# A change to a kernel

A Trainium2 kernel in Tile. Each change is traced through the code before it is run; then its result is given, and at the end why.

## The inputs

From the reference program:

~~~python
kernel_name = 'mk_adj_resnorm_d4_adj_128_351ec7'
~~~

The reference program's inputs, by name, type and shape:

~~~text
x: float32 [4096, 128]
adj: float32 [4096, 4096]
L0_gnn_W: float32 [128, 128]
L0_gnn_a: float32 [256, 1]
L1_gnn_W0: float32 [3, 128, 256]
L1_gnn_b0: float32 [256]
L1_gnn_W1: float32 [3, 256, 128]
L1_gnn_b1: float32 [128]
L2_gnn_weight: float32 [128, 128]
L2_gnn_att_src: float32 [1, 4, 32]
L2_gnn_att_dst: float32 [1, 4, 32]
L2_gnn_bias: float32 [128]
L3_gnn_W_self: float32 [128, 128]
L3_gnn_W_neigh: float32 [128, 128]
~~~

## The kernel

This version passes the check below. Parts that the changes do not touch are left out, as marked.

~~~python
from collections import deque
from contextlib import ExitStack
import numpy as np
import concourse.bass as bass
import concourse.tile as tile
from concourse import mybir
from concourse.masks import make_identity
from concourse._compat import with_exitstack
F32 = mybir.dt.float32
BF16 = mybir.dt.bfloat16
I32 = mybir.dt.int32
AF = mybir.ActivationFunctionType
ALU = mybir.AluOpType
AX = mybir.AxisListType
PSUM = bass.MemoryType.PSUM
P = 128
IB = 512
TB = IB // P
WB = 2 * IB
OWN, OWN4 = 704, 576
LN_EPS = 1e-5
ALPHA = 0.2
E_MAX = 60.0
GAP = 64.0
@with_exitstack
def adj_resnorm_d4(ctx: ExitStack, tc: tile.TileContext, x_in, xT_in, adj, adjT, w0g, w0gT, a0, w1a, b1a,
                   w1b, b1b, w2, w2T, att_src, att_dst, b2, w3s, w3n, out):
    nc = tc.nc
    N, F = x_in.shape
    NT = N // P
    NB = N // IB
    NW = N // WB
    HID = w1a.shape[2]
    HH = HID // P
    H = att_src.shape[1]
    FO = F // H
    const = ctx.enter_context(tc.tile_pool(name="const", bufs=1))
    state = ctx.enter_context(tc.tile_pool(name="state", bufs=1))
    small = ctx.enter_context(tc.tile_pool(name="small", bufs=3))
    def load_const(src, shape, name):
        t = const.tile(shape, F32, name=name)
        nc.scalar.dma_start(t, src)
        return t
    x = state.tile([P, NT, F], F32, name="x")
    xT = state.tile([P, N], F32, name="xT")
# ... lines 46 to 50 left out
    B1A, B1B, W2 = [const.tile(shape, F32, name=name) for name, shape in (("B1A", [P, HH]), ("B1B", [P, 1]), ("W2", [P, F]))]
    ATS, ATD, B2R = [const.tile(shape, F32, name=name) for name, shape in (("ATS", [P, 1]), ("ATD", [P, 1]), ("B2R", [P, F]))]
    W2S = const.tile([P, F + H], F32, name="W2S")
    W3 = const.tile([P, 2, F], F32, name="W3")
    ident = const.tile([P, P], F32, name="ident")
    make_identity(nc, ident)
    eps = const.tile([P, 1], F32, name="eps")
    nc.vector.memset(eps, LN_EPS)
    ones = const.tile([P, 1], F32, name="ones")
    nc.vector.memset(ones, 1.0)
    rdeg = const.tile([P, NT], F32, name="rdeg")
    mv = const.tile([P, NT, 2], F32, name="mv")
    es = const.tile([P, NT, H], F32, name="es")
    cs = const.tile([P, NT, H], F32, name="cs")
    deg = const.tile([P, NT, NW + 1], F32, name="deg")
    flag = const.tile([1, 1], I32, name="flag")
    WD = const.tile([P, 96], F32, name="WD")
    selD = const.tile([96, H, P], BF16, name="selD")
    def later_inputs():
        for t, src in ((B1A, b1a), (B1B, b1b), (W2, w2), (ATS, att_src.rearrange("o h f -> (h f) o")),
                       (ATD, att_dst.rearrange("o h f -> (h f) o")), (B2R, b2.to_broadcast([P, F])), (W2S[:, 0:F], w2T),
                       (W3[:, 0, :], w3n), (W3[:, 1, :], w3s)):
            tc.keep_in_program_order(nc.sync.dma_start(t, src))
    def later_constants(psum, name):
        with tc.tile_pool(name="setup", bufs=1) as pool:
            att = pool.tile([P, 2, H], F32, name="att")
            nc.vector.memset(att, 0.0)
            for h in range(H):
                hp = slice(h * FO, (h + 1) * FO)
                for s, v in enumerate((ATS, ATD)):
                    tc.keep_in_program_order(nc.vector.tensor_copy(att[hp, s, h:h + 1], v[hp, :]))
            nc.vector.memset(WD, 0.0)
            pw = psum.tile([P, 2, H], F32, name=name)
            nc.tensor.matmul(pw, W2, att.rearrange("p s h -> p (s h)"), start=True, stop=True)
            nc.vector.tensor_copy(W2S[:, F:F + H], pw[:, 0, :])
            for part in range(3):
                nc.vector.tensor_copy(WD[:, 32 * part:32 * part + H], pw[:, 1, :])
            rows = pool.tile([96, H], F32, name="rows")
            nc.vector.tensor_reduce(rows, ident[0:96, :].rearrange("p (q c) -> p c q", q=4)[:, 0:H, 0:3], AX.X, ALU.add)
            nc.vector.tensor_copy(selD, rows[:, :, None].to_broadcast([96, H, P]))
            tc.keep_in_program_order(nc.vector.tensor_tensor(W3[:, 1, :], W3[:, 1, :], ident, ALU.add))
            mean = pool.tile([P, P], F32, name="mean")
            nc.vector.memset(mean, 1.0 / F)
            pw = psum.tile([P, 2 * F], F32, name=name)
            nc.tensor.matmul(pw, mean, W3.rearrange("p s f -> p (s f)"), start=True, stop=True)
            nc.vector.tensor_sub(W3.rearrange("p s f -> p (s f)"), W3.rearrange("p s f -> p (s f)"), pw)
    def chunk(pool, src, ib, c, name="chunk"):
        t = pool.tile([P, TB, IB], F32, name=name)
        nc.sync.dma_start(t, src[ib, c])
        return t
    def transpose4(pool, name, src):
        p = pool.tile([P, TB, P], F32, name=name)
        for k in range(TB):
            nc.tensor.transpose(p[:, k, :], src(k), ident)
        return p
    def stats(r, t):
        st = small.tile([P, 6], F32, name="st")
        nc.vector.bn_stats(st, r)
        nc.vector.bn_aggr(mv[:, t, :], st)
    def normalize(r, ts):
        s = small.tile([P, len(ts)], F32, name="rstd")
        nc.scalar.activation(s, mv[:, ts[0]:ts[-1] + 1, 1], AF.Sqrt, bias=eps)
        nc.vector.reciprocal(s, s)
        for k, t in enumerate(ts):
            nc.vector.tensor_scalar(r[:, k, :], r[:, k, :], mv[:, t, 0:1], s[:, k:k + 1],
                                    op0=ALU.subtract, op1=ALU.mult)
    def normalize_x(g, pool, name):
        normalize(x[:, g * TB:(g + 1) * TB, :], range(g * TB, (g + 1) * TB))
        p = transpose4(pool, name, lambda k: x[:, g * TB + k, :])
        nc.scalar.copy(xT[:, g * IB:(g + 1) * IB], p.rearrange("p k i -> p (k i)"))
    def layer0_general(ps_acc, ps_tr, ps_mm):
        nc.scalar.dma_start(xT, xT_in)
        nc.scalar.dma_start(x, x_in.rearrange("(t p) f -> p t f", p=P))
        with tc.tile_pool(name="g0", bufs=1) as l0:
            hw = state.tile([P, NT, F], F32, name="hw", tag="v")
            ep = l0.tile([P, N], F32, name="ep")
            em = l0.tile([P, N], F32, name="em")
            with tc.tile_pool(name="g0a", bufs=2) as l0a, tc.tile_pool(name="g0ld", bufs=4) as ld:
                u = l0a.tile([P, NT, 2], F32, name="u", bufs=1)
                for g in range(NB):
                    blk = slice(g * IB, (g + 1) * IB)
                    pT = ps_acc.tile([P, IB], F32, name="pacc")
                    nc.tensor.matmul(pT, W0, xT[:, blk], start=True, stop=True)
                    hwT = l0a.tile([P, IB], F32, name="hwT")
                    nc.scalar.copy(hwT, pT)
                    pn = ps_mm.tile([P, TB, F], F32, name="pmm")
                    for k in range(TB):
                        nc.tensor.matmul(pn[:, k, :], xT[:, g * IB + k * P:g * IB + (k + 1) * P], W0,
                                         start=True, stop=True)
                    nc.vector.tensor_copy(hw[:, g * TB:(g + 1) * TB, :], pn)
                    pu = ps_tr.tile([P, TB, 2], F32, name="ptr")
                    for k in range(TB):
                        nc.tensor.matmul(pu[:, k, :], hwT[:, k * P:(k + 1) * P], A0, start=True, stop=True)
                    nc.vector.tensor_copy(u[:, g * TB:(g + 1) * TB, :], pu)
                up = l0a.tile([P, NT, 2, 3], BF16, name="up", bufs=1)
                un = l0a.tile([P, NT, 2, 3], BF16, name="un", bufs=1)
# ... lines 147 to 152 left out
                sel = l0a.tile([6, 2, P], F32, name="sel", bufs=1)
                nc.vector.memset(sel, 0.0)
                nc.vector.memset(sel[0:3, 0, :], 1.0)
                nc.vector.tensor_scalar(sel[:, 1, :], sel[:, 0, :], -1.0, 1.0, op0=ALU.mult, op1=ALU.add)
                for ib in range(NB):
                    pe = ps_acc.tile([6, IB], F32, name="pacc")
                    for c in range(NB):
                        a = chunk(ld, adjT, ib, c)
                        pos = l0a.tile([P, TB, IB], BF16, name="pos")
                        neg = l0a.tile([P, TB, IB], BF16, name="neg")
                        nc.vector.tensor_scalar(pos, a, 0.0, None, op0=ALU.is_gt)
                        nc.vector.tensor_scalar(neg, a, 0.0, None, op0=ALU.is_lt)
                        for k in range(TB):
                            jt = c * TB + k
                            nc.tensor.matmul(pe, up[:, jt].rearrange("p s t -> p (s t)"), pos[:, k, :],
                                             start=jt == 0, stop=False)
                            nc.tensor.matmul(pe, un[:, jt].rearrange("p s t -> p (s t)"), neg[:, k, :],
                                             start=False, stop=jt == NT - 1)
                    parts = l0a.tile([6, IB], F32, name="parts")
                    nc.scalar.copy(parts, pe)
                    for s, e in ((0, ep), (1, em)):
                        pb = ps_mm.tile([P, IB], F32, name="pmm")
                        nc.tensor.matmul(pb, sel[:, s, :], parts, start=True, stop=True)
                        blk = e[:, ib * IB:(ib + 1) * IB]
                        nc.scalar.copy(blk, pb)
                        nc.vector.scalar_tensor_tensor(blk, blk, ALPHA, blk, op0=ALU.mult, op1=ALU.max)
                lo = l0a.tile([P, 2], F32, name="lo", bufs=1)
                nc.vector.tensor_reduce(lo[:, 0:1], ep, AX.X, ALU.min)
                nc.vector.tensor_reduce(lo[:, 1:2], em, AX.X, ALU.min)
                nc.vector.tensor_tensor(lo[:, 0:1], lo[:, 0:1], lo[:, 1:2], ALU.min)
                for e in (ep, em):
                    nc.vector.tensor_scalar(e, e, lo[:, 0:1], GAP, op0=ALU.subtract, op1=ALU.add)
            with tc.tile_pool(name="g0r", bufs=2) as l0r:
                for t in range(NT):
                    a = l0r.tile([P, N], F32, name="arow")
                    nc.sync.dma_start(a.rearrange("p (w i) -> p w i", w=NW), adj[:, t // 2, :, t % 2, :].rearrange("w p i -> p w i"))
                    s = l0r.tile([P, N], F32, name="s")
                    m = small.tile([P, 1], F32, name="m")
                    mq = small.tile([P, 4], F32, name="mq")
                    nc.vector.scalar_tensor_tensor(s, a, 0.0, ep, op0=ALU.is_gt, op1=ALU.mult)
                    for h in range(4):
                        q = slice(h * N // 4, (h + 1) * N // 4)
                        sn = l0r.tile([P, N // 4], F32, name="sn")
                        nc.vector.scalar_tensor_tensor(sn, a[:, q], 0.0, em[:, q], op0=ALU.is_lt, op1=ALU.mult)
                        nc.vector.tensor_tensor_reduce(s[:, q], s[:, q], sn, 1.0, 0.0, ALU.add, ALU.max,
                                                       accum_out=mq[:, h:h + 1])
                    nc.vector.tensor_reduce(m, mq, AX.X, ALU.max)
                    nc.vector.tensor_scalar_mul(m, m, -1.0)
                    z = small.tile([P, 1], F32, name="zr")
# ... lines 202 to 204 left out
                    gT = l0r.tile([P, NT, P], F32, name="gT", bufs=1)
                    po = ps_acc.tile([P, F], F32, name="pacc")
# ... lines 207 to 209 left out
                    for jt in range(NT):
                        nc.tensor.matmul(po, gT[:, jt, :], hw[:, jt, :], start=jt == 0, stop=jt == NT - 1)
                    nc.vector.scalar_tensor_tensor(x[:, t, :], po, z, x[:, t, :], op0=ALU.mult, op1=ALU.add)
                    stats(x[:, t, :], t)
            for g in range(NB):
                normalize_x(g, ps_tr, "ptr")
    def layer0(ld, ps_acc, ps_tr, ps_mm):
        with tc.tile_pool(name="l0", bufs=1) as l0, tc.tile_pool(name="l0w", bufs=2) as l0w, \
                tc.tile_pool(name="l0k", bufs=3) as l0k, \
                tc.tile_pool(name="ps_den", bufs=2, space=PSUM) as ps_den:
            hw = state.tile([P, NT, F], F32, name="hw", tag="v")
            numT = state.tile([P, N], F32, name="numT", tag="yn")
            edges = xT
            u = l0.tile([P, NT, 2], F32, name="u")
            both = l0.tile([P, NT, 32], BF16, name="both")
            xp = l0.tile([P, NT, 32], BF16, name="xp")
            e = l0.tile([P, NT], F32, name="e")
            xe = l0.tile([P, NT], F32, name="xe")
            den = l0.tile([P, NT], F32, name="den")
            bad = l0.tile([P, NB * NB + 2], F32, name="bad")
            sel = l0.tile([P, 2], F32, name="sel")
            nc.vector.memset(both, 0.0)
            nc.vector.memset(xp, 0.0)
            for col in range(2):
                nc.vector.tensor_reduce(sel[:, col:col + 1],
                                        ident.rearrange("p (q c) -> p q c", q=4)[:, :, 3 * col:3 * col + 3],
                                        AX.XY, ALU.add)
            def split3(dst, col, v):
                for part in range(3):
                    nc.vector.tensor_copy(dst[:, :, col + part], v)
                    if part < 2:
                        nc.vector.tensor_sub(v, v, dst[:, :, col + part])
            def masks(a, pinned=False):
                pos = l0w.tile([P, TB, IB], BF16, name="pos", bufs=5)
                r = nc.vector.tensor_scalar(pos, a, 0.0, None, op0=ALU.is_gt)
                if pinned:
                    tc.keep_in_program_order(r)
                return pos
            nought = l0.tile([P, P], BF16, name="nought")
            nc.vector.memset(nought, 0.0)
            def keep_busy(moving, n):
                idle = ps_tr.tile([P, IB], F32, name="ptr")
                for k in range(n):
                    nc.tensor.matmul(idle, nought, moving(k), start=True, stop=True)
            keep_busy(lambda k: xp.rearrange("p t c -> p (t c)")[:, 0:IB], 28)
            WA = l0.tile([P, F + 4], F32, name="WA")
            nc.vector.memset(WA[:, F + 2:F + 4], 0.0)
            pw = ps_mm.tile([P, 2], F32, name="pmm")
            nc.tensor.matmul(pw, W0T, A0, start=True, stop=True)
            nc.vector.tensor_copy(WA[:, 0:F], W0)
            nc.vector.tensor_copy(WA[:, F:F + 2], pw)
            begun = []
            for g in range(NB):
                for half in range(2):
                    two = slice(g * TB + 2 * half, g * TB + 2 * half + 2)
                    pn = ps_mm.tile([P, 2, F + 4], F32, name="pmm")
                    for k in range(2):
                        t = g * TB + 2 * half + k
                        nc.tensor.matmul(pn[:, k, :], xT[:, t * P:(t + 1) * P], WA, start=True, stop=True)
                    nc.vector.tensor_copy(u[:, two, :], pn[:, :, F:F + 2])
                    nc.vector.tensor_copy(hw[:, two, :], pn[:, :, 0:F])
                if g % 2:
                    a = chunk(ld, adjT, 0, 3 + g // 2)
                    begun.append((a, masks(a, True)))
                if g % 4 == 3:
                    half = slice((g - 3) * TB, (g + 1) * TB)
                    split3(both[:, half, :], 0, u[:, half, 0])
            def count_bad(a, n):
                junk = l0w.tile([P, TB, IB], mybir.dt.float8e4, name="junk", bufs=1)
                nc.scalar.activation(junk, a, AF.Relu, scale=-1.0, accum_out=bad[:, n:n + 1], saturate=False)
            ordered = []
            def in_order(r):
                if ordered:
                    if ordered[-1] is not None:
                        tc.add_manual_dep(r.ins, ordered[-1].ins.name, mybir.DependencyInfo(
                            mybir.DependencyClass.NoSync, mybir.DependencyReason.DATA), reason="in_order")
                    ordered.append(r)
            def edge_sums(pe, pos, j, wgt, first, last):
                for k in range(TB):
                    in_order(nc.tensor.matmul(pe[32 * k:32 * k + 32, :], wgt[:, j * TB + k, :], pos[:, k, :],
                                              start=first, stop=last))
            def columns(parts):
                pc = ps_tr.tile([P, TB, 2], F32, name="ptr")
                for k in range(TB):
                    nc.tensor.matmul(pc[:, k, :], parts[:, k * P:(k + 1) * P], sel, start=True, stop=True)
                return pc
            def product(p, j, a, first, last):
                for k in range(TB):
                    in_order(nc.tensor.matmul(p, hw[:, j * TB + k, :], a[:, k, :], start=first and k == 0,
                                              stop=last and k == TB - 1))
            def diagonal_sums(i, p, pe, a, pos):
                edge_sums(pe, pos, i, xp, True, True)
                nc.scalar.copy(edges[:, i * IB:(i + 1) * IB], pe)
            def diagonal_product(i, p, pe, a, pos):
                product(p, i, a, i == 0, True)
                nc.scalar.copy(numT[:, i * IB:(i + 1) * IB], p)
            def add(i, p, pe):
                for acc, part in ((numT, p), (edges, pe)):
                    blk = acc[:, i * IB:(i + 1) * IB]
                    nc.vector.tensor_add(blk, part, blk)
            def above_sums(i, kept):
                pe = ps_mm.tile([P, IB], F32, name="pmm")
                for n, (j, a) in enumerate(kept):
                    edge_sums(pe, masks(a), j, xp, n == 0, n == len(kept) - 1)
                blk = edges[:, i * IB:(i + 1) * IB]
                nc.vector.tensor_add(blk, pe, blk)
            def above_products(i, kept):
                p = ps_acc.tile([P, IB], F32, name="pacc")
                for n, (j, a) in enumerate(kept):
                    product(p, j, a, n == 0, n == len(kept) - 1)
                blk = numT[:, i * IB:(i + 1) * IB]
                nc.vector.tensor_add(blk, p, blk)
            def scores(i, pe):
                tb = slice(i * TB, (i + 1) * TB)
                parts = l0w.tile([P, IB], F32, name="parts", bufs=1)
                (nc.vector.tensor_copy if i < 4 else nc.scalar.copy)(parts, pe)
                sums = columns(parts)
                nc.vector.tensor_copy(e[:, tb], sums[:, :, 0])
                nc.vector.tensor_copy(den[:, tb], sums[:, :, 1])
                nc.vector.scalar_tensor_tensor(e[:, tb], e[:, tb], ALPHA, e[:, tb], op0=ALU.mult, op1=ALU.max)
                nc.vector.tensor_scalar(xe[:, tb], e[:, tb], -E_MAX, E_MAX, op0=ALU.max, op1=ALU.min)
                nc.scalar.activation(xe[:, tb], xe[:, tb], AF.Exp)
                nc.vector.tensor_mul(hw[:, tb, :], hw[:, tb, :], xe[:, tb][:, :, None].to_broadcast([P, TB, F]))
                split3(xp[:, tb, :], 3, xe[:, tb])
                nc.vector.tensor_copy(both[:, tb, 3:6], xp[:, tb, 3:6])
            rest = None
            kept = {}
            for i in range(3):
                p = None
                pe = ps_den.tile([P, IB], F32, name="pden")
                order = [*range(i + 3, NB), *range(i - 1), i + 1, i + 2, *range(max(i - 1, 0), i + 1)]
                kept[i], known = [], []
                for n, j in enumerate(order):
# ... lines 343 to 355 left out
                    count_bad(a, i * NB + n)
                    if n == 1 and rest:
                        diagonal_product(*rest)
                        diagonal_sums(*rest)
                    if n == 2 and i == 2:
                        above_sums(0, kept[0][:1])
                        above_products(0, kept[0][:1])
                    if j <= i and p is None and n > 0:
                        p = ps_acc.tile([P, IB], F32, name="pacc")
                    if j < i:
                        known.append((j, a))
                    while n > 0 and known:
                        j, a = known.pop(0)
                        product(p, j, a, j == 0, False)
                scores(i, pe)
                rest = (i, p, pe, own, pos)
            kept[0] = kept[0][1:]
            waiting = []
            ordered.append(None)
            for i in range(3, NB):
                if i == 4:
# ... lines 377 to 379 left out
                pe = ps_den.tile([P, IB], F32, name="pden")
                p = None
                def sums_of(i, j, pe, first, last, pool=None, name="chunk"):
                    a = chunk(pool or ld, adjT, i, j, name)
                    pos = masks(a)
                    edge_sums(pe, pos, j, both, first, last)
                    count_bad(a, i * NB + j)
                    return j, a, pos
                last_sums = i == NB - 1
                groups = [first[:2], first[2:4], [*first[4:], i - 1, i]]
                if len(groups[2]) > 3:
                    groups = [first[:3], first[3:5], [*first[5:], i - 1, i]]
                for g, group in enumerate(groups):
                    if g == 0 and waiting:
                        for n, j in enumerate(waiting):
                            kept[i - 1].append(sums_of(i - 1, j, rest[2], False, n == len(waiting) - 1, l0k, f"keep{j - i + 1}")[:2])
                        scores(i - 1, rest[2])
                    got = [sums_of(i, j, pe, j == first[0], last_sums and j == i) for j in group]
                    if g == 1:
                        diagonal_sums(*rest)
                        above_sums(i - 3, kept[i - 3])
                        diagonal_product(*rest)
                    if g == 0:
                        p = ps_acc.tile([P, IB], F32, name="pacc")
                    for n, (j, a, pos) in enumerate(got):
                        if j < i:
                            product(p, j, a, j == 0, False)
                        if g == 1 and n == 0:
                            above_products(i - 3, kept.pop(i - 3))
                    if g == 2:
                        rest = (i, p, pe, got[-1][1], got[-1][2])
                waiting = list(range(i + 1, min(i + 3, NB)))
                if i == 5:
                    later_inputs()
                if i == 7:
                    later_constants(ps_mm, "pmm")
            scores(NB - 1, rest[2])
            last = NB * NB
            nc.vector.tensor_reduce(bad[:, last:last + 1], e, AX.X, ALU.max)
            nc.vector.tensor_scalar(bad[:, last:last + 1], bad[:, last:last + 1], E_MAX, None, op0=ALU.is_gt)
            nc.vector.tensor_reduce(bad[:, last + 1:last + 2], e, AX.X, ALU.min)
            nc.vector.tensor_scalar(bad[:, last + 1:last + 2], bad[:, last + 1:last + 2], -E_MAX, None, op0=ALU.is_lt)
            def finish(i):
                tb = slice(i * TB, (i + 1) * TB)
                nc.vector.tensor_add(den[:, tb], columns(edges[:, i * IB:(i + 1) * IB])[:, :, 1], den[:, tb])
                z = small.tile([P, TB], F32, name="z")
                nc.vector.tensor_scalar_max(z, den[:, tb], 1e-27)
                nc.vector.reciprocal(z, z)
                nc.vector.scalar_tensor_tensor(z, den[:, tb], 0.0, z, op0=ALU.is_gt, op1=ALU.mult)
                q = transpose4(ps_tr, "ptr", lambda k: numT[:, (i * TB + k) * P:(i * TB + k + 1) * P])
                for k in range(TB):
                    t = i * TB + k
                    nc.vector.scalar_tensor_tensor(x[:, t, :], q[:, k, :], z[:, k:k + 1], x[:, t, :],
                                                   op0=ALU.mult, op1=ALU.add)
                    stats(x[:, t, :], t)
                normalize_x(i, ps_tr, "ptr")
# ... lines 436 to 438 left out
            for g in range(0, len(again), 3):
                got = []
                for i, j in again[g:g + 3]:
                    a = chunk(ld, adjT, i, j)
                    if j == i + 3:
                        rows[i] = ps_den.tile([P, IB], F32, name="pden"), None
                    edge_sums(rows[i][0], masks(a), j, xp, j == i + 3, j == NB - 1)
                    got.append((i, j, a))
                if g == 3:
                    diagonal_sums(*rest)
                if g in (6, 9):
                    above_sums(NB - 5 + g // 3, kept[NB - 5 + g // 3])
                for i, j, a in got:
                    if j == i + 3:
                        rows[i] = rows[i][0], ps_acc.tile([P, IB], F32, name="pacc")
                    product(rows[i][1], j, a, j == i + 3, j == NB - 1)
                    if j == NB - 1:
                        add(i, rows[i][1], rows[i][0])
                        todo.append(i)
                    elif todo:
                        finished.append(todo.pop(0))
                        finish(finished[-1])
                if g == 3:
                    diagonal_product(*rest)
                    todo.append(NB - 1)
                if g in (6, 9):
                    above_products(NB - 5 + g // 3, kept[NB - 5 + g // 3])
                    todo.append(NB - 5 + g // 3)
            for i in todo:
                finish(i)
                finished.append(i)
            total = small.tile([P, 2], F32, name="total")
            nc.vector.tensor_reduce(total[:, 0:1], bad, AX.X, ALU.add)
            nc.vector.tensor_scalar(total[:, 1:2], total[:, 0:1], 0.0, None, op0=ALU.not_equal)
            pb = ps_mm.tile([1, 2], F32, name="pmm")
            nc.tensor.matmul(pb, ones, total, start=True, stop=True)
            nc.vector.tensor_copy(flag, pb[:, 1:2])
        return finished
    def network(usual):
        with ExitStack() as whole:
            enter = lambda **kw: whole.enter_context(tc.tile_pool(reuse_waits="tile", **kw))
            with ExitStack() as first, ExitStack() as l1h_pool:
                ps_acc, ps_tr, ps_mm = [first.enter_context(tc.tile_pool(name=n, bufs=2, space=PSUM, reuse_waits="tile"))
                                        for n in ("ps_acc", "ps_tr", "ps_mm")]
# ... lines 483 to 488 left out
                dv = state.tile([96, N], BF16, name="dv")
                l1w = l1h_pool.enter_context(tc.tile_pool(name="l1w", bufs=2, reuse_waits="tile"))
                l1h = l1h_pool.enter_context(tc.tile_pool(name="l1h", bufs=1, reuse_waits="tile"))
                W1A = l1h.tile([P, 3, HID], F32, name="W1A")
                nc.scalar.dma_start(W1A, w1a.rearrange("k p f -> p k f"))
                W1B = l1h.tile([P, 3 * HH, F], F32, name="W1B")
                nc.scalar.dma_start(W1B, w1b.rearrange("k (h p) f -> p (k h) f", p=P))
                def elu(dst, p, bias):
                    r = l1w.tile([P, IB], F32, name="elu_r")
                    n = l1w.tile([P, IB], F32, name="elu_n")
                    nc.scalar.activation(r, p, AF.Relu, bias=bias)
                    nc.vector.tensor_scalar(n, p, bias, 0.0, op0=ALU.add, op1=ALU.min)
                    nc.scalar.activation(n, n, AF.Exp)
                    nc.vector.scalar_tensor_tensor(dst, n, -1.0, r, op0=ALU.add, op1=ALU.add)
                def propagate(stationary, order=range(NB), beside=None):
                    for ib in range(NB):
                        p = ps_acc.tile([P, IB], F32, name="pacc")
                        for n, c in enumerate(order):
                            a = chunk(ld, adjT, ib, c)
                            for k in range(TB):
                                nc.tensor.matmul(p, stationary(c * TB + k), a[:, k, :], start=n == 0 and k == 0,
                                                 stop=n == NB - 1 and k == TB - 1)
                            if beside and n == 0:
                                beside(p, ib)
                        yield ib, slice(ib * IB, (ib + 1) * IB), p
                t1 = state.tile([P, NT, F], F32, name="t1", tag="yn")
                t1T = l1h.tile([P, N], F32, name="t1T")
                hT = l1h.tile([P, HH, N], F32, name="hT")
                wd = l1h.tile([P, HH, F], F32, name="wd")
                nc.vector.tensor_sub(wd, W1B[:, 0:HH, :], W1B[:, 2 * HH:3 * HH, :])
                w2x = l1h.tile([P, HH, F], F32, name="w2x")
# ... lines 520 to 524 left out
                v = state.tile([P, NT, F], F32, name="v")
                for ib, blk, p in propagate(lambda jt: t1[:, jt, :]):
                    t2T = l1w.tile([P, IB], F32, name="t2T")
                    nc.vector.scalar_tensor_tensor(t2T, p, 2.0, xT[:, blk], op0=ALU.mult, op1=ALU.subtract)
                    for hh in range(HH):
                        ph = ps_mm.tile([P, IB], F32, name="pmm")
                        for k, r in enumerate((xT[:, blk], t1T[:, blk], t2T)):
                            nc.tensor.matmul(ph, W1A[:, k, hh * P:(hh + 1) * P], r, start=k == 0, stop=k == 2)
                        elu(hT[:, hh, blk], ph, B1A[:, hh:hh + 1])
                    q = ps_tr.tile([P, TB, F], F32, name="ptr")
                    for k in range(TB):
                        for hh in range(HH):
                            nc.tensor.matmul(q[:, k, :], hT[:, hh, (ib * TB + k) * P:(ib * TB + k + 1) * P],
                                             w2x[:, hh, :], start=hh == 0, stop=hh == HH - 1)
                    nc.vector.tensor_copy(v[:, ib * TB:(ib + 1) * TB, :], q)
                w = state.tile([P, NT, F], F32, name="w", tag="yn")
                h0T = xT
                def times_w1(p, ib):
                    for hh in range(HH):
                        nc.tensor.matmul(p, W1B[:, HH + hh, :], hT[:, hh, ib * IB:(ib + 1) * IB], start=False, stop=False)
                for ib, blk, p in propagate(lambda jt: v[:, jt, :], beside=times_w1):
                    lvT = l1w.tile([P, IB], F32, name="t2T")
# ... lines 547 to 549 left out
                    ph = ps_mm.tile([P, IB], F32, name="pmm")
                    for hh in range(HH):
                        nc.tensor.matmul(ph, wd[:, hh, :], hT[:, hh, blk], start=hh == 0, stop=hh == HH - 1)
                    nc.scalar.copy(h0T[:, blk], ph)
            ps_nd = enter(name="ps_nd", bufs=1, space=PSUM)
# ... lines 555 to 557 left out
            hc = state.tile([P, NT, H, FO], F32, name="hc", tag="v")
            y = xT.rearrange("p (t f) -> p t f", f=F)
            first_sums = ExitStack()
            ps_first = first_sums.enter_context(tc.tile_pool(name="ps_first", bufs=1, space=PSUM, reuse_waits="tile"))
            l2w = enter(name="l2w", bufs=1)
            def block_end(ib, p):
                blk = slice(ib * IB, (ib + 1) * IB)
                tb = slice(ib * TB, (ib + 1) * TB)
                oT = l2w.tile([P, IB], F32, name="oT", tag="z")
                rn = l2w.tile([P, 2, IB], F32, name="rn", tag="nd")
                r, n = rn[:, 0, :], rn[:, 1, :]
                nc.vector.tensor_add(oT, p, h0T[:, blk])
                nc.vector.tensor_scalar(n, oT, B1B, 0.0, op0=ALU.add, op1=ALU.min)
                nc.scalar.activation(n, n, AF.Exp)
                nc.scalar.activation(r, oT, AF.Relu, bias=B1B)
# ... lines 573 to 579 left out
                s = small.tile([P, TB], F32, name="rstd")
                m = small.tile([P, TB], F32, name="mean")
# ... lines 582 to 591 left out
                nc.scalar.activation(m[:, 0:1], m[:, 0:1], AF.Exp, scale=0.0)
                nc.gpsimd.tensor_tensor(x[:, tb, :], x[:, tb, :], B2R[:, None, :].to_broadcast([P, TB, F]), ALU.add)
                for half in range(2):
                    two = slice(ib * TB + 2 * half, ib * TB + 2 * half + 2)
                    pn = ps_x.tile([P, 2, F + H], F32, name="px")
                    for k in range(2):
                        t = ib * TB + 2 * half + k
                        nc.tensor.matmul(pn[:, k, :], xT[:, t * P:(t + 1) * P], W2S, start=True, stop=True)
                    yield
                    nc.scalar.activation(cs[:, two, :], pn[:, :, F:F + H], AF.Exp, scale=0.2)
                    nc.scalar.activation(es[:, two, :], pn[:, :, F:F + H], AF.Exp, scale=0.8)
                    for k in range(2):
                        t = ib * TB + 2 * half + k
                        nc.vector.tensor_mul(hc[:, t], pn[:, k, 0:F].rearrange("p (h f) -> p h f", f=FO),
                                             cs[:, t, :][:, :, None].to_broadcast([P, H, FO]))
                ended.append(ib)
            def block_targets(ib):
                blk = slice(ib * IB, (ib + 1) * IB)
                pd = ps_x.tile([96, IB], F32, name="px")
                nc.tensor.matmul(pd, WD, xT[:, blk], start=True, stop=True)
                yield
                nc.scalar.activation(pd, pd, AF.Exp, scale=-0.8)
# ... lines 614 to 620 left out
            def weights(nt, head, den):
                return cs[:, nt, head:head + 1].to_broadcast([P, FO]) if den else hc[:, nt, head, :]
            class Pass:
                def __init__(self, blocks, heads):
                    self.blocks, self.heads = blocks, heads
                    self.parts = [(h, b) for h in heads for b in blocks]
                    self.wide = len(blocks) == 2
                    self.mp, self.half = blocks[0] // 2, blocks[0] % 2
                    self.D, self.made = None, 0
                    self.sums = ps_nd
                def load(self, nt):
                    if self.wide:
                        if nt % 2 == 0:
                            self.a2 = ld.tile([P, 2, WB], F32, name="chunk")
                            nc.sync.dma_start(self.a2, adj[self.mp, nt // 2])
                        a = self.a2[:, nt % 2, :]
                        ap = ps_a[nt % len(ps_a)].tile([P, WB], F32, name="a")
                    else:
                        if nt % 4 == 0:
                            self.a2 = ld.tile([P, 2, WB], F32, name="chunk").rearrange("p r (t i) -> p r t i", t=2)
                            for r in range(2):
                                nc.sync.dma_start(self.a2[:, r], adj[self.mp, nt // 2 + r, :, :, self.half * IB:(self.half + 1) * IB])
                        if nt % 2 == 0:
                            self.ap2 = ps_a[nt // 2 % 2].tile([P, WB], F32, name="a").rearrange("p (t i) -> p t i", t=2)
# ... lines 645 to 651 left out
                def targets(self, parts=range(4)):
                    if self.D is None:
                        self.D = l2w.tile([P, 4, IB], F32, name="D", bufs=2)
                    size = 2 if self is passes[2] else 1
                    for some in (parts[i:i + size] for i in range(0, len(parts), size)):
                        ds = []
                        for q, (pool, name) in zip(some, ((ps_x, "px"), (ps_p, "pp"))):
                            head, block = self.parts[q]
                            ds.append(pool.tile([P, IB], F32, name=name))
                            nc.tensor.matmul(ds[-1], selD[:, head, :], dv[:, block * IB:(block + 1) * IB], start=True, stop=True)
                        yield
                        for q, d in zip(some, ds):
                            nc.scalar.copy(self.D[:, q, :], d)
                            self.made += 1
                def step(self, nt, a, ap):
                    assert self.made == 4
                    tau = l2w.tile([P, 4, IB], F32, name="tau", bufs=4)
                    tau2 = l2w.tile([P, 4, IB], F32, name="tau2", bufs=4)
                    n = 2 if self.wide else 1
                    flat = lambda t: t.rearrange("p q i -> p (q i)")
                    for q in range(0, 4, n):
                        head = self.parts[q][0]
                        nc.vector.scalar_tensor_tensor(flat(tau[:, q:q + n]), flat(self.D[:, q:q + n]),
                                                       es[:, nt, head:head + 1], ap, op0=ALU.max, op1=ALU.mult)
                    if self.wide:
                        t, t2 = flat(tau), flat(tau2)
# ... lines 678 to 681 left out
                    else:
                        own = OWN4 // 2
                        rep = lambda v, q: v[:, None, :].to_broadcast([P, q, v.shape[1]])
                        nc.vector.tensor_tensor(tau2[:, 0:2, 0:own], tau[:, 0:2, 0:own], rep(ap[:, 0:own], 2), ALU.mult)
                        nc.gpsimd.tensor_tensor(tau2[:, 0:2, own:IB], tau[:, 0:2, own:IB], rep(a[:, own:IB], 2), ALU.mult)
                        nc.gpsimd.tensor_tensor(tau2[:, 2:4, :], tau[:, 2:4, :], rep(a, 2), ALU.mult)
                    return tau, tau2
                def product(self, is_den, nt, r):
                    if nt == 0 and is_den:
                        self.den = self.sums.tile([P, IB], F32, name="den")
                    elif nt == 0:
                        self.num = self.sums.tile([P, IB], F32, name="num")
                    acc = self.den if is_den else self.num
                    for q, (head, _) in enumerate(self.parts):
                        nc.tensor.matmul(acc[32 * q:32 * q + 32, :], weights(nt, head, is_den), r[:, q, :],
                                         start=nt == 0, stop=nt == NT - 1)
                    if nt == NT - 1:
                        if is_den:
                            self.nd = (acc3[:, 0:WB].rearrange("p (q i) -> p q i", q=2) if self is passes[1]
                                       else l2w.tile([P, 2, IB], F32, name="nd"))
                        nc.scalar.copy(self.nd[:, int(is_den), :], acc)
                def finish(self):
                    more = (ps_p, "pp") if self in passes[0:2] else (ps_nd, "den") if self is passes[-1] else None
                    turn = lambda pool, name, i: transpose4(pool, name, lambda k: self.nd[:, i, k * P:(k + 1) * P])
                    q = turn(ps_x, "px", 1)
                    if more:
                        qn = turn(*more, 0)
                    yield
                    rd = small.tile([P, TB, 4], F32, name="rd")
                    nc.vector.reciprocal(rd, q.rearrange("p k (g f) -> p k g f", f=FO)[:, :, :, 0])
                    if not more:
                        qn = turn(ps_x, "px", 0)
                        yield
                    z = l2w.tile([P, TB, 4, FO], F32, name="z")
                    nc.vector.tensor_mul(z.rearrange("p k q f -> p (k q) f"), qn.rearrange("p k (g f) -> p (k g) f", f=FO),
                                         rd.rearrange("p k g -> p (k g)")[:, :, None].to_broadcast([P, TB * 4, FO]))
                    n, f = len(self.blocks), slice(self.heads[0] * FO, (self.heads[-1] + 1) * FO)
                    for i, b in enumerate(self.blocks):
                        xb = x[:, b * TB:(b + 1) * TB, f].rearrange("p k (h f) -> p k h f", f=FO)
                        eng = nc.vector if self is passes[-1] else nc.gpsimd
                        eng.tensor_tensor(xb, z.rearrange("p k (h b) f -> p k h b f", b=n)[:, :, :, i, :], xb, ALU.add)
                    yield
            def layer3_blocks(blocks):
                yield
                s = small.tile([P, 2 * TB], F32, name="rstd2")
                for j, b in enumerate(blocks):
                    q = transpose4(ps_x, "px", lambda k: x[:, b * TB + k, :])
                    yield
                    xb = l2w.tile([P, TB, P], F32, name="xb", tag="z")
# ... lines 731 to 738 left out
                    for half in range(2):
                        pool, name = ((ps_nd, "den") if final else (ps_p, "pp") if blocks[0] == 0 else (ps_x, "px"))
                        q = (pool if half else ps_x).tile([P, 2, 2, F], F32, name=name if half else "px")
                        for k in range(2):
                            nc.tensor.matmul(q[:, k].rearrange("p s f -> p (s f)"), xb[:, 2 * half + k, :],
                                             W3.rearrange("p s f -> p (s f)"), start=True, stop=True)
                        qs.append((half, q))
                        if half == 0 and (final or blocks[0] == 0):
# ... lines 747 to 757 left out
            def layer3_product(blocks):
                first, last = blocks[0] == 0, blocks[-1] == NB - 1
                done = None
                for ib in range(NB):
                    parts = 2 if last and ib == NB - 1 else 1
                    n = IB // parts
                    for lo in range(0, IB, n):
                        blk = slice(ib * IB + lo, ib * IB + lo + n)
                        p = (ps_nd.tile([P, n], F32, name="num") if last and (ib + lo // n) % 2 else
                             ps_p.tile([P, n], F32, name="pp"))
                        for c in blocks:
                            if lo == 0:
                                a = chunk(ld, adjT, ib, c)
                            for k in range(TB):
                                end = c == blocks[-1] and k == TB - 1
                                nc.tensor.matmul(p, y[:, c * TB + k, :], a[:, k, lo:lo + n], start=c == blocks[0] and k == 0,
                                                 stop=end)
                                if done and k == 1:
                                    layer3_out(done)
                                    done = None
                                yield end
                        if first:
                            nc.scalar.copy(acc3[:, blk], p)
                        else:
                            nc.vector.tensor_add(acc3[:, blk], p, acc3[:, blk])
                        if last:
                            done = range((ib * IB + lo) // P, (ib * IB + lo + n) // P)
                        yield True
                if done:
                    layer3_out(done)
            def layer3_out(ts):
                q = ps_x.tile([P, len(ts), P], F32, name="px")
                o = l2w.tile([P, len(ts), F], F32, name="o", tag="tau", bufs=4)
                for k, t in enumerate(ts):
                    nc.tensor.transpose(q[:, k, :], acc3[:, t * P:(t + 1) * P], ident)
                for k, t in enumerate(ts):
                    nc.vector.scalar_tensor_tensor(o[:, k, :], q[:, k, :], rdeg[:, t:t + 1], x[:, t, :],
                                                   op0=ALU.mult, op1=ALU.add)
                    stats(o[:, k, :], t)
                s = small.tile([P, len(ts)], F32, name="rstd")
                m = small.tile([P, len(ts)], F32, name="mean")
# ... lines 799 to 809 left out
            acc3 = state.tile([P, N], F32, name="acc3", tag="yn")
            with tc.manual_schedule(engines={mybir.EngineType.PE, mybir.EngineType.DVE, mybir.EngineType.Activation,
# ... lines 812 to 821 left out
                todo += [(p, nt) for p in passes[2:] for nt in range(NT)]
                ahead = None
                def one(queue):
                    while queue:
                        r = next(queue[0], None)
                        if r is not None or queue[0].gi_frame is not None:
                            return r
                        queue.popleft()
                    return True
                def start_product(blocks):
                    pieces.append(layer3_product(blocks))
                    return
                    yield
                def load():
                    nonlocal ahead
                    if todo and todo[0][0] is not passes[1]:
                        ahead = todo[0][0].load(todo[0][1])
                def step():
                    this, nt = todo.popleft()
                    assert nt // TB in ended
                    tau, tau2 = this.step(nt, *ahead)
                    behind.append((this, nt, tau, tau2))
                    if nt == NT - 1 and this is passes[0]:
                        chains.append(passes[2].targets())
# ... lines 846 to 860 left out
                def products():
                    if len(behind) > 2:
                        this, nt, _, tau2 = behind.popleft()
                        num(this, nt, tau2)
                    this, nt, tau, tau2 = behind.popleft()
                    this.product(True, nt, tau)
                    num(this, nt, tau2)
                    this, nt, tau, _ = behind[0]
                    this.product(True, nt, tau)
                for ib in range(NB):
                    early = ib == 1
                    p = ps_nd.tile([P, IB], F32, name="num") if early else ps_p.tile([P, IB], F32, name="pp")
# ... lines 873 to 938 left out
def kernel(x, adj, L0_gnn_W, L0_gnn_a, L1_gnn_W0, L1_gnn_b0, L1_gnn_W1, L1_gnn_b1, L2_gnn_weight,
# ... lines 940 to 943 left out
    def blocks(v, rows, cols):
        return v.reshape(v.shape[0] // rows, rows // P, P, v.shape[1] // cols, cols).transpose(3, 0, 2, 1, 4)
# ... lines 946 to 955 left out
    for name, value in host.items():
        v = np.ascontiguousarray(value)
        arrays[f"in_{name}"] = v
        args.append(nc.dram_tensor(f"in_{name}", v.shape, mybir.dt.from_np(v.dtype), kind="ExternalInput").ap())
    args.append(nc.dram_tensor("out_0", x.shape, mybir.dt.from_np(x.dtype), kind="ExternalOutput").ap())
# ... lines 961 to 965 left out
~~~

## The check

Each version is built for the chip and then run in the instruction-level simulator with its race detector on. The run must end, and the outputs must be finite and agree with the reference within bounds. A version can fail by a data race, a semaphore race, a deadlock, NaN or inf, wrong values, a read of memory that it has not written, or a refusal by the build. The simulator fills memory that was never written with NaN and refuses most reads of bytes that still belong to an earlier tile. Tile gives a tile its slot at its first write; tiles of one tag take their slots in the order in which the code first writes them, while other ready work may be reordered; a deadlock over slots is found when the kernel is built.

## Change 1, to the kernel above

~~~diff
--- before.py
+++ after.py
@@ -291,7 +291,7 @@
             def columns(parts):
                 pc = ps_tr.tile([P, TB, 2], F32, name="ptr")
                 for k in range(TB):
-                    nc.tensor.matmul(pc[:, k, :], parts[:, k * P:(k + 1) * P], sel, start=True, stop=True)
+                    in_order(nc.tensor.matmul(pc[:, k, :], parts[:, k * P:(k + 1) * P], sel, start=True, stop=True))
                 return pc
             def product(p, j, a, first, last):
                 for k in range(TB):
@@ -393,7 +393,6 @@
                     if g == 0 and waiting:
                         for n, j in enumerate(waiting):
                             kept[i - 1].append(sums_of(i - 1, j, rest[2], False, n == len(waiting) - 1, l0k, f"keep{j - i + 1}")[:2])
-                        scores(i - 1, rest[2])
                     got = [sums_of(i, j, pe, j == first[0], last_sums and j == i) for j in group]
                     if g == 1:
                         diagonal_sums(*rest)
@@ -404,6 +403,8 @@
                     for n, (j, a, pos) in enumerate(got):
                         if j < i:
                             product(p, j, a, j == 0, False)
+                        if g == 0 and n == 0 and waiting:
+                            scores(i - 1, rest[2])
                         if g == 1 and n == 0:
                             above_products(i - 3, kept.pop(i - 3))
                     if g == 2:
@@ -413,12 +414,6 @@
                     later_inputs()
                 if i == 7:
                     later_constants(ps_mm, "pmm")
-            scores(NB - 1, rest[2])
-            last = NB * NB
-            nc.vector.tensor_reduce(bad[:, last:last + 1], e, AX.X, ALU.max)
-            nc.vector.tensor_scalar(bad[:, last:last + 1], bad[:, last:last + 1], E_MAX, None, op0=ALU.is_gt)
-            nc.vector.tensor_reduce(bad[:, last + 1:last + 2], e, AX.X, ALU.min)
-            nc.vector.tensor_scalar(bad[:, last + 1:last + 2], bad[:, last + 1:last + 2], -E_MAX, None, op0=ALU.is_lt)
             def finish(i):
                 tb = slice(i * TB, (i + 1) * TB)
                 nc.vector.tensor_add(den[:, tb], columns(edges[:, i * IB:(i + 1) * IB])[:, :, 1], den[:, tb])
@@ -452,6 +447,8 @@
                     if j == i + 3:
                         rows[i] = rows[i][0], ps_acc.tile([P, IB], F32, name="pacc")
                     product(rows[i][1], j, a, j == i + 3, j == NB - 1)
+                    if j == 3:
+                        scores(NB - 1, rest[2])
                     if j == NB - 1:
                         add(i, rows[i][1], rows[i][0])
                         todo.append(i)
@@ -467,6 +464,11 @@
             for i in todo:
                 finish(i)
                 finished.append(i)
+            last = NB * NB
+            nc.vector.tensor_reduce(bad[:, last:last + 1], e, AX.X, ALU.max)
+            nc.vector.tensor_scalar(bad[:, last:last + 1], bad[:, last:last + 1], E_MAX, None, op0=ALU.is_gt)
+            nc.vector.tensor_reduce(bad[:, last + 1:last + 2], e, AX.X, ALU.min)
+            nc.vector.tensor_scalar(bad[:, last + 1:last + 2], bad[:, last + 1:last + 2], -E_MAX, None, op0=ALU.is_lt)
             total = small.tile([P, 2], F32, name="total")
             nc.vector.tensor_reduce(total[:, 0:1], bad, AX.X, ALU.add)
             nc.vector.tensor_scalar(total[:, 1:2], total[:, 0:1], 0.0, None, op0=ALU.not_equal)
~~~

### Trace

1. The hunks, in order.
 - `columns`: its four matmuls into a `ptr` tile (ps_tr, 2 slots) go through `in_order`.
 - Main loop: `scores(i - 1, rest[2])` leaves its place before group 0's `sums_of`.
 - It returns after the first `got` entry of group 0, under `g == 0 and n == 0 and waiting`.
 - After the loop, `scores(NB - 1, rest[2])` and four `bad` column operations go.
 - Second sweep: `scores(NB - 1, rest[2])` is called after the product with `j == 3`.
 - The four `bad` operations return after the last `finish`, before `total`.

2. Does the new chaining close a cycle? `in_order` acts only when `ordered` is non-empty, so `scores(0..2)` are unchanged; after `ordered.append(None)` the first entry gets no edge. In `scores(3)` the columns matmuls need `parts`, copied from `rest[2]`. Its last edge sums come from the `waiting` calls, earlier in the chain. The `ptr` slots depend on DVE reads or on `finish` transposes of earlier data. Those transposes are not chained, and need no later product. Nothing points forward.

3. Is `scores(i - 1)` still ahead of every consumer? It writes e, den, xe, hw, xp and `both` for block i-1. Take NB = 8 as a trial size. Trip i=4: `first` presumably holds blocks 7, 0, 1 and 2, in an order that is not printed, since its definition is left out. Block 3 is named explicitly in group 2 through `i - 1`. Group 0 edge sums then use `both` of other blocks. Group 1's `diagonal_sums(*rest)` and `diagonal_product(*rest)` need xp and hw of block 3, and follow. At i=7, `above_sums(4, kept[4])` needs xp of 5 and 6, both written by then.

4. Can `waiting` or `rest` be wrong at the new call? At i=3 `waiting` is empty, and scores(2) was called in the first loop. At i=4 it is [4,5]; at i=7 it is [7]. It is reassigned only after all groups, while `rest` changes only at g == 2. Group 0 is non-empty, so the n == 0 trip runs once.

5. Do the slots hold? `rest[2]` and the current `pe` are both ps_den tiles; `rest[2]` already had to live until group 1's `diagonal_sums`, so its lifetime does not grow. `parts` has one slot, filled and drained within each scores. The open accumulations, in ps_acc and ps_den tiles, and the columns output sit in different pools, and PSUM is padded to a bank, so columns' `first_mm` clears another bank's bits only, as the Trainium skill describes the zero region.

6. Second sweep: `again` is defined in left-out lines. Its users show j starting at i+3 and ending at NB-1, so `j == 3` can only be (0, 3), met once. If row 0 comes first, group g=0 uses blocks 3, 4, 5 of xp and hw, scored earlier. The first read of block NB-1 is at g == 3 at the soonest, in `diagonal_sums(*rest)` or an edge sum with j = NB-1. scores(NB-1) precedes it. A row-0-late order would break this, but no printed line shows such an order.

7. Is `rest[2]` complete and still alive at (0,3)? Its last edge sum has `last_sums and j == i`, issued in the last trip. `rows[0]` takes a ps_den slot before scores(NB-1); the tile from row NB-2 was last read in that trip's group 1, so one slot is free. `rest[2]` is later used at g == 3 by `diagonal_sums`, unchanged. A scan of the pden count with NB = 8 shows row 1 starting inside group g=3, before that call, which would want a third slot if the tile of `rows[0]` were still held; that count is the same before the change, in code that passes, so it does not count against the change (NB = 10 gives row 0 seven entries and removes it).

8. Does `finish` suffer? Its `columns` reads `edges` for row i, complete after `add` or `diagonal_sums`/`above_sums`, all earlier. It then precedes `normalize_x`, which overwrites that xT block; Tile tracks that write after read.

9. The `bad` columns: `e` is filled for every block by scores, with scores(NB-1) in the first sweep group. Both extra columns are written before `tensor_reduce(total[:, 0:1], bad, ...)`. `finish` touches neither `e` nor `bad`.

10. Weighing: the riskiest new access is the block NB-1 read of xp in `diagonal_sums(*rest)`, closed by the call at `j == 3` preceding `if g == 3` work. The remaining doubt is the hidden `again` order. No fault follows from the printed lines; a pass is forecast.

Verdict before the run: it passes the check (chance of passing: 83 in 100).

### Result

The version passed the check. It also gave the right result on a Trainium2 chip.

## Why change 1 passed

A near version read memory that it had not written, or went out of bounds:

~~~text
RuntimeError: Attempt to read data for sbuf tensor e_134 (id: 35) accessed memory that's partially uninitialized
~~~

From that version to this one:

~~~diff
--- before.py
+++ after.py
@@ -415,9 +415,4 @@
                 if i == 7:
                     later_constants(ps_mm, "pmm")
-            last = NB * NB
-            nc.vector.tensor_reduce(bad[:, last:last + 1], e, AX.X, ALU.max)
-            nc.vector.tensor_scalar(bad[:, last:last + 1], bad[:, last:last + 1], E_MAX, None, op0=ALU.is_gt)
-            nc.vector.tensor_reduce(bad[:, last + 1:last + 2], e, AX.X, ALU.min)
-            nc.vector.tensor_scalar(bad[:, last + 1:last + 2], bad[:, last + 1:last + 2], -E_MAX, None, op0=ALU.is_lt)
             def finish(i):
                 tb = slice(i * TB, (i + 1) * TB)
@@ -470,4 +465,9 @@
                 finish(i)
                 finished.append(i)
+            last = NB * NB
+            nc.vector.tensor_reduce(bad[:, last:last + 1], e, AX.X, ALU.max)
+            nc.vector.tensor_scalar(bad[:, last:last + 1], bad[:, last:last + 1], E_MAX, None, op0=ALU.is_gt)
+            nc.vector.tensor_reduce(bad[:, last + 1:last + 2], e, AX.X, ALU.min)
+            nc.vector.tensor_scalar(bad[:, last + 1:last + 2], bad[:, last + 1:last + 2], -E_MAX, None, op0=ALU.is_lt)
             total = small.tile([P, 2], F32, name="total")
             nc.vector.tensor_reduce(total[:, 0:1], bad, AX.X, ALU.add)
~~~

The most fragile place is the whole-tile read of `e`. `nc.vector.tensor_reduce(bad[:, last:last + 1], e, AX.X, ALU.max)` covers all NT columns, while each `scores(i, pe)` writes only four, `e[:, tb]`.

Change 1 moves `scores(NB - 1, rest[2])` from just before that reduce into the second sweep, under `if j == 3`. The reduce therefore has to move too. Placed after `for i in todo: finish(i)` and before `total`, it follows every `scores` call, and `total` still sees both extra `bad` columns.

The near version left the four `bad` operations right after the main loop, ahead of the relocated call. The last block's four columns were then still unwritten, and the simulator reported `e_134` "partially uninitialized". The message names the tensor but not the instruction; the reader is likely the max reduce, the first whole-tile read. The two versions differ only in the place of these lines.

The rule comes from the code and the check: Tile derives dependences from the accesses in the order written, so a read written before its producer is not made to wait for it, and never-written memory is NaN-filled.

The other moved producer, `scores(i - 1, rest[2])`, still stands before group 1's `diagonal_sums(*rest)` and before the `i - 1` member of group 2.

The trace in hindsight. Step 9 decided it: it found `e` filled by every `scores` call before the relocated reduces, the exact order the near version lacked. Step 10 instead ranked the `xp` read in `diagonal_sums(*rest)` as riskiest; that access is also closed, but no run shown broke there.

Step 2's "The `ptr` slots depend on DVE reads or on `finish` transposes" is incomplete: the `ptr` tile of `normalize_x` is released by `nc.scalar.copy(xT[...], ...)`. This still points backward, so its finding stands.

Steps 3, 6, 7 and 9 lean on the left-out `first` and `again`. The pass settles that their order serves these reads. Step 7's three-slot count for NB = 8 was made for a row-by-row `again` with row 0 first; the result shows no deadlock but does not reveal that order. Its example of NB = 10 does not fit the printed code: `if g % 4 == 3` fills columns 0 to 2 of `both` four blocks at a time, so no printed line would fill them for blocks 8 and 9.

To carry over. When a call that fills one slice of a tile is moved later, find every read of the whole tile, such as a final reduce, and check that it moved behind the last filling call.
